# A change to a kernel

A Trainium2 kernel in Tile for eight cores. Each change is traced through the code before it is run; then its result is given, and at the end why.

## The inputs

From the reference program:

~~~python
kernel_name = 'mk_adaln_d1_jaxref_r4_969ac7'
_drawn_inputs = setup_float32
def setup_float32(seed: int=0):
    np.random.seed(seed)
    _w = jnp.asarray
    def _L0_attn_setup():
        import jax, jax.numpy as jnp
        import numpy as np
        HIDDEN = 512
        NUM_HEADS = 16
        HEAD_DIM = HIDDEN // NUM_HEADS
        RANK = 64
        BATCH = 1
        SEQ = 512
        key = jax.random.key(0)
        k1, k2, k3, k4, k5 = jax.random.split(key, 5)
        s_in = 0.02
        return {'hidden_states': jax.random.normal(k1, (BATCH, SEQ, HIDDEN), jnp.float32), 'Wq': jax.random.normal(k2, (RANK, HIDDEN), jnp.float32) * s_in, 'Wk': jax.random.normal(k3, (RANK, HIDDEN), jnp.float32) * s_in, 'Wv': jax.random.normal(k4, (HIDDEN, HIDDEN), jnp.float32) * s_in, 'Wo': jax.random.normal(k5, (HIDDEN, HIDDEN), jnp.float32) * s_in}
    _L0_attn_in = _L0_attn_setup()
    def _L0_ffn_setup():
        import math
        import jax, jax.numpy as jnp
        import numpy as np
        DIM = 512
        RANK = 8
        B, T = (4, 1024)
        def _orthogonal(key, n):
            a = jax.random.normal(key, (n, n), dtype=jnp.float32)
            q, r = jnp.linalg.qr(a)
            q = q * jnp.sign(jnp.diagonal(r))[None, :]
            return q
        key = jax.random.key(0)
        kx, kf = jax.random.split(key)
        x = jax.random.normal(kx, (B, T, DIM), dtype=jnp.float32)
        fkeys = jax.random.split(kf, RANK)
        factors = jnp.stack([_orthogonal(fkeys[r], DIM) * (r + 1) ** (-0.5) for r in range(RANK)])
        bias = jnp.zeros((DIM,), dtype=jnp.float32)
        return {'x': x, 'factors': factors, 'bias': bias}
    _L0_ffn_in = _L0_ffn_setup()
    _L0_c = _w((lambda *s: np.random.randn(*s).astype(np.float32) * 0.05)(4, 512))
    _L0_wmod = _w((lambda *s: np.random.randn(*s).astype(np.float32) * 0.05)(512, 6 * 512) * 512 ** (-0.5))
    _d = {'L0_attn_hidden_states': _L0_attn_in['hidden_states'], 'L0_attn_Wq': _L0_attn_in['Wq'], 'L0_attn_Wk': _L0_attn_in['Wk'], 'L0_attn_Wv': _L0_attn_in['Wv'], 'L0_attn_Wo': _L0_attn_in['Wo'], 'L0_ffn_factors': _L0_ffn_in['factors'], 'L0_ffn_bias': _L0_ffn_in['bias'], 'L0_c': _L0_c, 'L0_wmod': _L0_wmod}
    _x0 = _d['L0_attn_hidden_states']
    _d['L0_attn_hidden_states'] = jax.random.normal(jax.random.fold_in(jax.random.key(0), 1), (4, 1024, 512), dtype=_x0.dtype)
    del _x0
    return _d
def setup_float32(seed=0):
    import zlib
    import numpy as np
    out = dict(_drawn_inputs(seed))
    spreads = {'L0_ffn_bias': (0.0, 0.877)}
    factors = {'L0_attn_Wq': 7.96, 'L0_attn_Wk': 7.449, 'L0_attn_Wv': 7.243, 'L0_attn_Wo': 7.234}
    for name, (base, spread) in spreads.items():
        noise = np.random.default_rng([zlib.crc32(name.encode()), seed]).standard_normal(out[name].shape)
        drawn = base * np.exp(spread * noise) if base else spread * noise
        out[name] = jnp.asarray(drawn.astype(out[name].dtype))
    for name, factor in factors.items():
        out[name] = (out[name] * factor).astype(out[name].dtype)
    return out
def setup_inputs():
    return {k: jnp.asarray(v).astype(jnp.bfloat16) for k, v in setup_float32(0).items()}
~~~

## The kernel

This version passes the check below.

~~~python
from concourse import bass, mybir
from concourse.libnrt import (
    PhysicalAddress,
    get_dma_mask_from_physical,
    logical_to_physical_core_id,
)
from concourse.kernels.custom_comms.operand import DstId, remote_transfer
from concourse.masks import make_identity
F32 = mybir.dt.float32
BF16 = mybir.dt.bfloat16
F16 = mybir.dt.float16
ALU = mybir.AluOpType
ACTF = mybir.ActivationFunctionType
ET = mybir.EngineType
AX = mybir.AxisListType
P = 128
D = 512
EPS = 1e-5
MAX_SCALE = 64.0
def input_shard_spec():
    cores = ("core_a", "core_b", "hbm")
    return {
        "L0_attn_hidden_states": (("core_a", "core_b"), "hbm", None),
        "L0_attn_Wo": (("core_b", "hbm"), None),
        "L0_ffn_factors": (None, ("core_b", "hbm"), None),
        "L0_wmod": (None, cores),
    }
class Route:
    def __init__(self, arm):
        self.arm = arm
        self.rank = arm.logical % 8
        self.first = arm.logical - self.rank
    def phys(self, rank):
        return logical_to_physical_core_id(self.first + rank, self.arm.node_id_4)
    def mask(self, rank):
        return get_dma_mask_from_physical(self.arm.pa.phys, self.phys(rank))
    def mask_between(self, src, dst):
        return get_dma_mask_from_physical(self.phys(src), self.phys(dst))
    def dst(self, rank):
        pa = PhysicalAddress.from_phys(self.phys(rank))
        return DstId(rid=pa.rid, pnc=pa.pnc)
    def die_masks(self):
        first = self.rank - self.rank % 4
        taken, res = 0, {}
        for k in sorted(
            range(first, first + 4), key=lambda k: (bin(self.mask(k)).count("1"), k)
        ):
            free = self.mask(k) & ~taken
            mine = [e for e in range(16) if free >> e & 1][:4]
            assert len(mine) == 4
            res[k] = sum(1 << e for e in mine)
            taken |= res[k]
        return res
def arms(tc, engines):
    for arm in tc.SwitchCoreId(engines, n=256):
        yield Route(arm)
def kernel(tc, ins, outs):
    nc = tc.nc
    with (
        tc.sbuf_pool(name="const", bufs=1) as cp,
        tc.sbuf_pool(name="work", bufs=2) as wp,
        tc.psum_pool(name="ps", bufs=1) as pp,
        tc.manual_schedule(
            engines={ET.PE, ET.Activation, ET.DVE, ET.Pool, ET.SP}
        ),
    ):
        build(tc, nc, ins, outs[0], cp, wp, pp)
def build(tc, nc, ins, out, cp, wp, pp):
    def ps(tag, shape, dt, name):
        return pp.tile(shape, dt, name=name, tag=tag)
    def sb(shape, dt, name):
        return cp.tile(shape, dt, name=name)
    c_sb = sb([4, D], BF16, "c_sb")
    x_sb = sb([P, 4, D], BF16, "x_sb")
    wm_sb = sb([P, 4, 384], BF16, "wm_sb")
    wqk_sb = sb([P, D], BF16, "wqk_sb")
    wo_sb = sb([P, D], BF16, "wo_sb")
    wv_sb = sb([P, 4, D], BF16, "wv_sb")
    f_sb = sb([P, 8, D], BF16, "f_sb")
    bias_sb = sb([P, D], BF16, "bias_sb")
    x_in = ins["L0_attn_hidden_states"]
    nc.scalar.dma_start(out=c_sb[:], in_=ins["L0_c"][:, :])
    nc.sync.dma_start(out=x_sb[:, 0, :], in_=x_in[0, 0:P, :])
    nc.sync.dma_start(
        out=wm_sb[:], in_=ins["L0_wmod"][:, :].rearrange("(t p) c -> p t c", p=P)
    )
    for t in range(1, 4):
        nc.sync.dma_start(out=x_sb[:, t, :], in_=x_in[0, t * P : (t + 1) * P, :])
    nc.sync.dma_start(out=wqk_sb[0:64, :], in_=ins["L0_attn_Wq"][:, :])
    nc.sync.dma_start(out=wqk_sb[64:128, :], in_=ins["L0_attn_Wk"][:, :])
    nc.sync.dma_start(out=wo_sb[:], in_=ins["L0_attn_Wo"][:, :])
    for h in range(2):
        nc.sync.dma_start(
            out=wv_sb[:, :, h * 256 : (h + 1) * 256],
            in_=ins["L0_attn_Wv"][:, h * 256 : (h + 1) * 256].rearrange("(t p) d -> p t d", p=P),
        )
    id_b = sb([P, P], BF16, "id_b")
    id_h = sb([P, P], F16, "id_h")
    ones_row = sb([1, P], F16, "ones_row")
    ones_col = sb([P, 1], BF16, "ones_col")
    ones_sq = sb([P, P], BF16, "ones_sq")
    mhalf = sb([P, 4], F32, "mhalf")
    wake = sb([1, 1], F32, "wake")
    make_identity(nc, id_b[:])
    nc.vector.memset(wake[:], 0.0)
    nc.vector.memset(ones_row[:], 1.0)
    nc.vector.memset(ones_col[:], 1.0)
    nc.vector.memset(mhalf[:], -0.5)
    nc.vector.memset(ones_sq[:], 1.0)
    nc.scalar.activation(wake[:], wake[:], ACTF.Exp)
    nc.vector.tensor_copy(id_h[:], id_b[:])
    zeros = sb([P, D], BF16, "zeros")
    nc.vector.memset(zeros[:], 0.0)
    def spin(n):
        for _ in range(n):
            nc.tensor.matmul(idle_ps[:], lhsT=id_b[:], rhs=zeros[:], start=True, stop=True)
    def load_factors(lo, hi):
        nc.vector.memset(f_sb[0:1, lo:hi, 0:1], 0.0)
        for g in range(lo, hi, 2):
            nc.sync.dma_start(
                out=f_sb[:, g : g + 2, :],
                in_=ins["L0_ffn_factors"][g : g + 2, :, :].rearrange("r d e -> d r e"),
            )
    mrow = sb([1, 3072], F16, "mrow")
    grow = sb([8, 384], BF16, "grow")
    wvo = sb([P, 4, 4, P], BF16, "wvo")
    fsum = sb([P, 4, D], BF16, "fsum")
    ka = [sb([65, D], F16, f"ka{h}") for h in range(2)]
    vp = [sb([P, 4, D], BF16, f"vp{h}") for h in range(2)]
    recv = sb([P, 8, 4, D], BF16, "recv")
    qa = sb([65, D], F16, "qa")
    kb = sb([P, D], F16, "kb")
    q2 = sb([P, D], F16, "q2")
    for h in range(2):
        nc.vector.memset(ka[h][64:65, :], MAX_SCALE)
    idle_ps = ps("x", [P, D], F32, "idle_ps")
    shared = [mrow, grow, wvo, fsum, ka[1], kb, vp[1], recv]
    with tc.collective(
        replica_groups=[list(range(8))], shared_outs=[s[:] for s in shared], sems=18
    ) as cc:
        s_mod, s_g, s_wvo, s_f, s_k = cc.sems[0:5]
        s_v = cc.sems[5:8]
        s_o = cc.sems[8:17]
        s_l = cc.sems[17]
        spin(3)
        ct_ps = ps("r", [P, 4, 4], BF16, "ct_ps")
        for t in range(4):
            nc.tensor.transpose(
                ct_ps[:, t, :], c_sb[:, t * P : (t + 1) * P], id_b[0:4, 0:4]
            )
        ce = sb([P, 4, 4], F32, "ce")
        sct = sb([P, 4, 4, 2], BF16, "sct")
        nc.scalar.activation(ce[:], ct_ps[:], ACTF.Exp, scale=-1.0)
        st = sb([P, 4, 6], F32, "st")
        ag = sb([P, 4, 2], F32, "ag")
        rstd = sb([P, 4], F32, "rstd")
        ve = sb([P, 4], F32, "ve")
        xn = sb([P, 4, D], F16, "xn")
        xt = sb([P, 4, D], F16, "xt")
        def stats(t):
            nc.vector.bn_stats(st[:, t, :], x_sb[:, t, :])
            nc.vector.bn_aggr(ag[:, t, :], st[:, t, :])
        def rsq(sl):
            nc.vector.tensor_scalar_add(ve[:, sl], ag[:, sl, 1], EPS)
            nc.gpsimd.tensor_tensor(
                out=rstd[:, sl], in0=ve[:, sl], in1=mhalf[:, sl], op=ALU.pow
            )
        def norm(t):
            nc.vector.tensor_scalar(
                out=xn[:, t, :], in0=x_sb[:, t, :], scalar1=ag[:, t, 0:1],
                scalar2=rstd[:, t : t + 1], op0=ALU.subtract, op1=ALU.mult,
            )
        def xpose(t, tag, eng):
            tp = ps(tag, [P, 4, P], F16, f"tp{t}")
            for dt in range(4):
                nc.tensor.transpose(tp[:, dt, :], xn[:, t, dt * P : (dt + 1) * P], id_h[:])
            o = xt[:, :, t * P : (t + 1) * P]
            if eng is nc.scalar:
                nc.scalar.copy(o, tp[:])
            else:
                nc.vector.tensor_copy(o, tp[:])
        stats(0)
        nc.vector.tensor_scalar_add(ce[:], ce[:], 1.0)
        nc.vector.reciprocal(ce[:], ce[:])
        for k in range(2):
            nc.vector.tensor_tensor(out=sct[:, :, :, k], in0=ct_ps[:], in1=ce[:], op=ALU.mult)
        spin(2)
        m_ps = ps("y", [8, 384], F32, "m_ps")
        for t in range(4):
            nc.tensor.matmul(
                m_ps[:], lhsT=sct[:, t, :, :].rearrange("p b k -> p (b k)"),
                rhs=wm_sb[:, t, :], start=t == 0, stop=t == 3,
            )
        spin(2)
        nc.vector.bn_stats(st[:, 1, :], x_sb[:, 1, :])
        nc.vector.bn_stats(st[:, 2, :], x_sb[:, 2, :])
        nc.vector.bn_aggr(ag[:, 1, :], st[:, 1, :])
        rsq(slice(0, 2))
        load_factors(0, 8)
        nc.vector.bn_stats(st[:, 3, :], x_sb[:, 3, :])
        nc.vector.bn_aggr(ag[:, 2, :], st[:, 2, :])
        mv = sb([8, 384], F16, "mv")
        mg = sb([8, 384], BF16, "mg")
        nc.scalar.copy(mv[:], m_ps[:])
        nc.scalar.copy(mg[:], m_ps[:])
        for src, dst, sem, to in (
            (mv, mrow, s_mod, "R S c -> S () (R c)"), (mg, grow, s_g, "R S c -> S R c")
        ):
            inc = cc.remote_dma_broadcast_einops(
                dst[:], src[:], remote_sem=sem, rearrange=to
            )
            cc.wait_inc(sem, inc, acquire=[dst[:]])
        nc.vector.bn_aggr(ag[:, 3, :], st[:, 3, :])
        rsq(slice(2, 4))
        wot = sb([P, 4, P], BF16, "wot")
        wot_ps = ps("s", [P, 4, P], BF16, "wot_ps")
        for ft in range(4):
            nc.tensor.transpose(wot_ps[:, ft, :], wo_sb[:, ft * P : (ft + 1) * P], id_b[:])
        nc.scalar.copy(wot[:], wot_ps[:])
        wqkt = sb([P, 4, P], BF16, "wqkt")
        wq_ps = ps("r", [P, 4, P], BF16, "wq_ps")
        for t in range(4):
            nc.tensor.transpose(wq_ps[:, t, :], wqk_sb[:, t * P : (t + 1) * P], id_b[:])
        nc.scalar.copy(wqkt[:], wq_ps[:])
        norm(0)
        norm(1)
        wvo_ps = ps("y", [P, 4, P], F32, "wvo_ps")
        def fuse(dts):
            for dt in dts:
                for ft in range(4):
                    nc.tensor.matmul(
                        wvo_ps[:, dt, :], lhsT=wv_sb[:, ft, dt * P : (dt + 1) * P],
                        rhs=wot[:, ft, :], start=ft == 0, stop=ft == 3,
                    )
        one = ones_row[0:1, 0:1]
        mc_ps = ps("r", [P, 4, 4], F32, "mc_ps")
        def columns(k, ch, row, unit):
            for t in range(4):
                o = ch * D + t * P
                nc.tensor.matmul(
                    mc_ps[:, k, t : t + 1], lhsT=row[0:1, o : o + P], rhs=unit,
                    start=True, stop=True,
                )
        fuse((0, 1))
        xpose(0, "t", nc.scalar)
        norm(2)
        norm(3)
        xpose(1, "o", nc.scalar)
        columns(0, 1, mrow, one)
        columns(1, 0, mrow, one)
        fuse((2, 3))
        mcol = sb([P, 4, 4], F32, "mcol")
        msh = sb([P, 4], F16, "msh")
        nc.vector.tensor_scalar_add(mcol[:, 0, :], mc_ps[:, 0, :], 1.0)
        nc.vector.tensor_copy(msh[:], mc_ps[:, 1, :])
        nc.vector.tensor_copy(mcol[:, 1, :], mc_ps[:, 1, :])
        wvo_my = sb([P, 4, P], BF16, "wvo_my")
        nc.scalar.copy(wvo_my[:], wvo_ps[:])
        def send(pairs):
            for rt in arms(tc, [ET.Pool]):
                for to, src, dst, sem in pairs:
                    if to == "die":
                        masks = rt.die_masks()
                    else:
                        masks = {rt.rank ^ 1: rt.mask(rt.rank ^ 1)}
                    cc.remote_dma_fused(
                        [
                            remote_transfer(
                                dst_ids=[rt.dst(k)], dma_engine_mask=masks[k],
                                remote_sem=sem.sem, src=src, dst=dst(rt),
                            )
                            for k in masks
                        ]
                    )
        send([("die", wvo_my[:], lambda rt: wvo[:, rt.rank % 4, :, :], s_wvo)])
        cc.wait_inc(s_wvo, 16, acquire=[wvo[:]])
        wqm = sb([P, 4, P], F16, "wqm")
        for t in range(4):
            nc.vector.tensor_scalar(
                out=wqm[:, t, :], in0=wqkt[:, t, :], scalar1=mcol[:, 0, t : t + 1],
                scalar2=None, op0=ALU.mult,
            )
        qb_ps = ps("s", [P, 1], F32, "qb_ps")
        for t in range(4):
            nc.tensor.matmul(
                qb_ps[:], lhsT=wqkt[:, t, :], rhs=msh[:, t : t + 1], start=t == 0, stop=t == 3
            )
        qb = sb([P, 1], F32, "qb")
        nc.vector.tensor_copy(qb[:], qb_ps[:])
        xpose(2, "x", nc.vector)
        xpose(3, "t", nc.scalar)
        gs = sb([8, 384], BF16, "gs")
        ga = sb([8, 384], BF16, "ga")
        qk_ps = [ps(tag, [P, 256], F32, f"qk_ps{tag}") for tag in ("o", "y")]
        def queries(h):
            for dt in range(4):
                nc.tensor.matmul(
                    qk_ps[h][:], lhsT=wqm[:, dt, :], rhs=xt[:, dt, h * 256 : (h + 1) * 256],
                    start=dt == 0, stop=dt == 3,
                )
        queries(0)
        columns(2, 4, mrow, one)
        columns(3, 3, mrow, one)
        queries(1)
        ht = sb([P, 4, D], F16, "ht")
        def mod(dt):
            nc.vector.tensor_scalar(
                out=ht[:, dt, :], in0=xt[:, dt, :], scalar1=mcol[:, 0, dt : dt + 1],
                scalar2=mcol[:, 1, dt : dt + 1], op0=ALU.mult, op1=ALU.add,
            )
        g_bc = [sb([P, D], BF16, f"g_bc{k}") for k in range(2)]
        def evac_act(dst, lo, h, to=0):
            nc.scalar.activation(
                dst[to : to + 64, h * 256 : (h + 1) * 256], qk_ps[h][lo : lo + 64, :], ACTF.Identity,
                bias=qb[lo : lo + 64, :],
            )
        def evac_dve(dst, lo, h):
            nc.vector.tensor_scalar(
                out=dst[0:64, h * 256 : (h + 1) * 256], in0=qk_ps[h][lo : lo + 64, :],
                scalar1=qb[lo : lo + 64, :], scalar2=None, op0=ALU.add,
            )
        def mod_act(dt):
            nc.scalar.activation(
                ht[:, dt, :], xt[:, dt, :], ACTF.Identity, bias=mcol[:, 1, dt : dt + 1],
                scale=mcol[:, 0, dt : dt + 1],
            )
        evac_act(ka[0], 64, 0)
        nc.vector.tensor_scalar(
            out=gs[:], in0=grow[:], scalar1=0.0, scalar2=-0.5, op0=ALU.is_ge, op1=ALU.add
        )
        nc.vector.tensor_tensor(out=ga[:], in0=grow[:], in1=gs[:], op=ALU.mult)
        nc.vector.tensor_scalar(
            out=ga[:], in0=ga[:], scalar1=0.125, scalar2=4.0, op0=ALU.max, op1=ALU.mult
        )
        nc.vector.tensor_tensor(out=ga[:], in0=ga[:], in1=gs[:], op=ALU.mult)
        def gate_rows(k, ch):
            first = ch * D // 384
            cut = 384 * (first + 1) - ch * D
            nc.sync.dma_start(
                out=g_bc[k][:, 0:cut],
                in_=ga[first : first + 1, 384 - cut :].unsqueeze(1).to_broadcast([1, P, cut]),
            )
            nc.sync.dma_start(
                out=g_bc[k][:, cut:],
                in_=ga[first + 1 : first + 2, 0 : D - cut].unsqueeze(1).to_broadcast([1, P, D - cut]),
            )
        gate_rows(0, 2)
        f2 = sb([P, 2, D], F16, "f2")
        nc.vector.tensor_tensor(
            out=f2[:], in0=f_sb[:, 0:2, :], in1=f_sb[:, 2:4, :], op=ALU.add
        )
        mod(0)
        mod_act(3)
        evac_dve(ka[0], 64, 1)
        send(
            [
                ("peer", ka[0][0:64, :], lambda rt: ka[1][0:64, :], s_k),
                ("peer", ka[0][0:64, :], lambda rt: kb[64:128, :], s_k),
            ]
        )
        cc.wait_inc(s_k, 32, acquire=[ka[1][0:64, :], kb[64:128, :]])
        nc.vector.memset(bias_sb[0:1, 0:1], 0.0)
        nc.sync.dma_start(
            out=bias_sb[:], in_=ins["L0_ffn_bias"][:].unsqueeze(0).to_broadcast([P, D])
        )
        gate_rows(1, 5)
        mod(1)
        mod_act(2)
        evac_act(qa, 0, 0)
        evac_act(qa, 0, 1)
        evac_act(q2, 0, 0, 64)
        evac_act(q2, 0, 1, 64)
        for k, add in ((2, 1.0), (3, 0.0)):
            nc.vector.tensor_scalar(
                out=mcol[:, k, :], in0=mc_ps[:, k, :], scalar1=add, scalar2=8.0 ** -0.5,
                op0=ALU.add, op1=ALU.mult,
            )
        cbsb = sb([P, 4, P], F16, "cbsb")
        def cb_rows():
            nc.gpsimd.tensor_scalar(
                out=cbsb[:, :, 0:64], in0=mcol[:, 2, :].unsqueeze(2).to_broadcast([P, 4, 64]),
                scalar1=1.0 / D, scalar2=None, op0=ALU.mult,
            )
            nc.gpsimd.tensor_copy(
                cbsb[:, :, 64:128], mcol[:, 3, :].unsqueeze(2).to_broadcast([P, 4, 64])
            )
        f_my = sb([P, D], BF16, "f_my")
        f_ps = ps("x", [P, D], F32, "f_ps")
        for g in range(4, 6):
            nc.tensor.matmul(f_ps[:], lhsT=id_b[:], rhs=f_sb[:, g, :], start=g == 4, stop=False)
        for g in range(2):
            nc.tensor.matmul(f_ps[:], lhsT=id_h[:], rhs=f2[:, g, :], start=False, stop=False)
        for g in range(6, 8):
            nc.tensor.matmul(f_ps[:], lhsT=id_b[:], rhs=f_sb[:, g, :], start=False, stop=g == 7)
        v_t = {}
        def project(t, dts=range(4)):
            if t not in v_t:
                v_t[t] = ps("tyxr"[t], [P, 4, P], F32, f"v_ps{t}")
            for dt in dts:
                nc.tensor.matmul(
                    v_t[t][:], lhsT=ht[:, dt, t * P : (t + 1) * P], rhs=wvo[:, :, dt, :],
                    start=dt == 0, stop=dt == 3,
                )
        def values(t):
            if t not in v_t:
                project(t)
            nc.vector.tensor_tensor(
                out=vp[0][:, t, :], in0=v_t[t][:].rearrange("p a b -> p (a b)"), in1=g_bc[0][:],
                op=ALU.mult,
            )
        def send_values(ts, sem):
            send(
                [("peer", vp[0][:, t, :], (lambda rt, t=t: vp[1][:, t, :]), sem) for t in ts]
            )
            cc.wait_inc(sem, 16 * len(ts), acquire=[vp[1][:, t, :] for t in ts])
        s_t = {}
        nms, pts, o_t, r_t, x2s, x2bs, rs2s, h2s = {}, {}, {}, {}, {}, {}, {}, {}
        def scores(i):
            s_ps = ps("s", [P, 2, D], F32, f"s_ps{i}")
            for h, (q, k, rows) in enumerate(
                ((qa, ka[0], slice(0, 64)), (q2, kb, slice(64, 128)))
            ):
                nc.tensor.matmul(
                    s_ps[:, h, :], lhsT=q[rows, i * P : (i + 1) * P], rhs=k[rows, :],
                    start=True, stop=True,
                )
            s_t[i] = s_ps
        def row_max(i):
            nm = nms[i] = wp.tile([P, 1], BF16, name="nm")
            nc.vector.tensor_reduce(
                out=nm[:], in_=s_t[i][:], axis=AX.XY, op=ALU.max, negate=True
            )
        def shift(i):
            rows = s_t[i][:, 0, 0:P]
            nc.tensor.matmul(
                rows, lhsT=nms[i][:].to_broadcast([P, P]), rhs=id_b[:], start=True, stop=True
            )
            nc.scalar.mul(qa[64:65, i * P : (i + 1) * P], rows[0:1, :], 1.0 / MAX_SCALE)
        def probs(i):
            t_ps = ps("t", [P, 8, P], F32, f"t_ps{i}")
            for jt in range(8):
                nc.tensor.matmul(
                    t_ps[:, jt, :], lhsT=ka[jt // 4][:, (jt % 4) * P : (jt % 4 + 1) * P],
                    rhs=qa[:, i * P : (i + 1) * P], start=True, stop=True,
                )
            pt = wp.tile([P, 8, P], BF16, name="pt")
            nc.scalar.activation(pt[:], t_ps[:], ACTF.Exp)
            pts[i] = pt
        rinvs = {}
        def row_sum(i):
            r_ps = ps("x", [P, 1], F32, f"r_ps{i}")
            for jt in range(8):
                nc.tensor.matmul(
                    r_ps[:], lhsT=pts[i][:, jt, :], rhs=ones_col[:], start=jt == 0, stop=jt == 7
                )
            rinvs[i] = wp.tile([P, 1], F32, name="rinv")
            nc.vector.reciprocal(rinvs[i][:], r_ps[:])
        def attend(i, jts, cols=None):
            if (i, cols) not in o_t:
                tag = "s" if cols == 1 else "or"[i % 2]
                o_t[i, cols] = ps(tag, [P, D], F32, f"o_ps{i}_{cols}")
            sl = slice(0, D) if cols is None else slice(cols * 256, cols * 256 + 256)
            for jt in jts:
                nc.tensor.matmul(
                    o_t[i, cols][:, sl], lhsT=pts[i][:, jt, :], rhs=vp[jt // 4][:, jt % 4, sl],
                    start=jt == 0, stop=jt == 7,
                )
        def resid(i, cols=None):
            sl = slice(0, D) if cols is None else slice(cols * 256, cols * 256 + 256)
            if i not in x2s:
                x2s[i] = wp.tile([P, D], F16, name="x2", bufs=3)
            nc.vector.scalar_tensor_tensor(
                out=x2s[i][:, sl], in0=o_t[i, cols][:, sl], scalar=rinvs[i][:],
                in1=x_sb[:, i, sl], op0=ALU.mult, op1=ALU.add,
            )
        st2s = {}
        def stats2(i, parts=1):
            if i not in st2s:
                st2s[i] = wp.tile([P, 2, 6], F32, name="st2")
            ag2 = wp.tile([P, 2], F32, name="ag2")
            ve2 = wp.tile([P, 1], F32, name="ve2")
            rs2 = wp.tile([P, 1], F32, name="rs2")
            if parts == 1:
                nc.vector.bn_stats(st2s[i][:, 0, :], x2s[i][:])
            else:
                nc.vector.bn_stats(st2s[i][:, 1, :], x2s[i][:, 256:512])
            nc.vector.bn_aggr(ag2[:], st2s[i][:, 0:parts, :])
            nc.vector.tensor_scalar_add(ve2[:], ag2[:, 1:2], EPS)
            nc.gpsimd.tensor_tensor(out=rs2[:], in0=ve2[:], in1=mhalf[:, 0:1], op=ALU.pow)
            rs2s[i] = rs2
        def rest(i, cols=slice(0, D)):
            if i not in x2bs:
                x2bs[i] = wp.tile([P, D], F32, name="x2b", bufs=3)
            nc.gpsimd.tensor_tensor(
                out=x2bs[i][:, cols], in0=x2s[i][:, cols], in1=b1_bc[:, cols], op=ALU.add
            )
        def turn(i, dts=range(4), tag="x"):
            t2 = ps(tag, [P, 4, P], F16, f"t2_{i}_{dts[0]}")
            if i not in h2s:
                h2s[i] = wp.tile([P, 4, P], F16, name="h2")
            lo, hi = dts[0], dts[-1] + 1
            for dt in dts:
                nc.tensor.transpose(t2[:, dt, :], x2s[i][:, dt * P : (dt + 1) * P], id_h[:])
            nc.scalar.copy(h2s[i][:, lo:hi, :], t2[:, lo:hi, :])
        outr = out[:, :, :].rearrange("b (h t p) d -> (b h) t p d", h=2, t=4)
        def mix(i, y, dts, cols=slice(0, D)):
            for dt in dts:
                nc.tensor.matmul(
                    y[:, cols], lhsT=h2s[i][:, dt, :], rhs=fc[:, dt, cols],
                    start=dt == 0, stop=dt == 3,
                )
        def finish(i, y, cols=slice(0, D)):
            nc.vector.scalar_tensor_tensor(
                out=recv[:, 0, i, cols], in0=y[:, cols], scalar=rs2s[i][:],
                in1=x2bs[i][:, cols], op0=ALU.mult, op1=ALU.add,
            )
        def gather(i, parts, local=None, after=None):
            for rt in arms(tc, [ET.Pool]):
                for cols, sems in parts if rt.rank else ():
                    sem = sems[rt.rank // 4 if len(sems) == 2 else 0]
                    cc.remote_dma_fused(
                        [
                            remote_transfer(
                                dst_ids=[rt.dst(0)], dma_engine_mask=rt.mask(0),
                                remote_sem=sem.sem, src=recv[:, 0, i, cols],
                                dst=recv[:, rt.rank, i, cols],
                            )
                        ],
                        local_sem=local,
                    )
                if rt.rank and after:
                    j, sem = after
                    cc.wait_inc(
                        sem, bin(rt.mask(0)).count("1"),
                        acquire_for_writing=[recv[:, 0, j, :]], block_collective=True,
                    )
        def store(pieces):
            for rt in arms(tc, [ET.Pool, ET.SP]):
                for i, cols, sem, lo, hi in () if rt.rank else pieces:
                    first = max(lo, 1)
                    n = sum(bin(rt.mask_between(s, 0)).count("1") for s in range(first, hi))
                    cc.wait_inc(sem, n, acquire=[recv[:, first:hi, i, cols]])
                    nc.sync.dma_start(
                        out=outr[lo:hi, i, :, cols].rearrange("r p d -> p r d"),
                        in_=recv[:, lo:hi, i, cols],
                    )
        def ffn(i, sems):
            y = ps("y", [P, D], F32, f"y_ps{i}")
            mix(i, y, range(4))
            finish(i, y)
            gather(i, [(full, sems)])
        full, left, right = slice(0, D), slice(0, 256), slice(256, D)
        fg = sb([P, 4, D], BF16, "fg")
        fs = sb([P, 4, D], BF16, "fs")
        fc = sb([P, 4, D], BF16, "fc")
        cm = sb([P, D], BF16, "cm")
        bb = sb([P, D], F32, "bb")
        bg = sb([P, D], F32, "bg")
        b1_bc = sb([P, D], F32, "b1_bc")
        def gain(t):
            if t == 0:
                nc.scalar.mul(fs[:, t, :], fg[:, t, :], mcol[:, 2, t : t + 1])
            else:
                nc.vector.tensor_scalar(
                    out=fs[:, t, :], in0=fg[:, t, :], scalar1=mcol[:, 2, t : t + 1],
                    scalar2=None, op0=ALU.mult,
                )
        nc.scalar.copy(f_my[:], f_ps[:])
        send([("die", f_my[:], lambda rt: fsum[:, rt.rank % 4, :], s_f)])
        cc.wait_inc(s_f, 16, acquire=[fsum[:]])
        cb_rows()
        project(0)
        scores(0)
        row_max(0)
        project(1)
        values(0)
        project(2, (0, 1))
        shift(0)
        project(2, (2,))
        probs(0)
        project(2, (3,))
        values(1)
        send_values([0, 1], s_v[0])
        values(2)
        send_values([2], s_v[1])
        scores(1)
        row_max(1)
        project(3)
        values(3)
        send_values([3], s_v[2])
        nc.gpsimd.tensor_tensor(out=bg[:], in0=bias_sb[:], in1=g_bc[1][:], op=ALU.mult)
        row_sum(0)
        nc.vector.tensor_tensor(
            out=fg[:], in0=fsum[:], in1=g_bc[1][:].unsqueeze(1).to_broadcast([P, 4, D]),
            op=ALU.mult,
        )
        attend(0, (0, 1, 2))
        shift(1)
        gain(0)
        attend(0, (4, 5))
        probs(1)
        gain(1)
        gain(2)
        gain(3)
        attend(0, (6, 3, 7))
        cm_ps = ps("y", [P, D], F32, "cm_ps")
        for t in range(4):
            nc.tensor.matmul(
                cm_ps[:], lhsT=cbsb[:, t, :], rhs=fg[:, t, :], start=t == 0, stop=t == 3
            )
        resid(0)
        stats2(0)
        scores(2)
        nc.scalar.copy(cm[0:64, :], cm_ps[0:64, :])
        nc.scalar.copy(cm[64:128, :], cm_ps[0:64, :])
        nc.scalar.copy(bb[0:64, :], cm_ps[64:128, :])
        nc.scalar.copy(bb[64:128, :], cm_ps[64:128, :])
        nc.gpsimd.tensor_tensor(out=b1_bc[:], in0=bb[:], in1=bg[:], op=ALU.add)
        rest(0)
        row_sum(1)
        row_max(2)
        nc.vector.tensor_tensor(
            out=fc[:], in0=fs[:], in1=cm[:].unsqueeze(1).to_broadcast([P, 4, D]),
            op=ALU.subtract,
        )
        attend(1, (0, 1, 2))
        turn(0)
        attend(1, (3, 4))
        shift(2)
        attend(1, (5,))
        probs(2)
        ffn(0, s_o[0:1])
        attend(1, (6, 7))
        resid(1)
        rest(1)
        scores(3)
        row_sum(2)
        row_max(3)
        stats2(1)
        attend(2, (0, 1, 2))
        turn(1)
        attend(2, (3, 4))
        shift(3)
        attend(2, (5,))
        probs(3)
        ffn(1, s_o[1:3])
        store([(0, full, s_o[0], 0, 8)])
        attend(2, (6, 7))
        resid(2)
        rest(2)
        row_sum(3)
        stats2(2)
        attend(3, range(6), 0)
        turn(2)
        attend(3, range(6, 8), 0)
        attend(3, range(3), 1)
        resid(3, 0)
        st2s[3] = wp.tile([P, 2, 6], F32, name="st2")
        nc.vector.bn_stats(st2s[3][:, 0, :], x2s[3][:, left])
        y_2 = ps("y", [P, D], F32, "y_2")
        mix(2, y_2[:], range(4))
        finish(2, y_2[:])
        rest(3, left)
        gather(2, [(full, s_o[3:5])], s_l)
        store([(1, full, s_o[1], 0, 4), (1, full, s_o[2], 4, 8)])
        turn(3, range(0, 2))
        attend(3, range(3, 8), 1)
        resid(3, 1)
        rest(3, right)
        stats2(3, 2)
        y_l = ps("t", [P, 2, D], F32, "y_l")
        y_r = ps("o", [P, D], F32, "y_r")
        mix(3, y_l[:, 0, :], range(0, 2), left)
        mix(3, y_r[:], range(0, 2), right)
        turn(3, range(2, 4), "r")
        mix(3, y_l[:, 0, :], range(2, 4), left)
        mix(3, y_r[:], range(2, 4), right)
        finish(3, y_l[:, 0, :], left)
        finish(3, y_r[:], right)
        gather(3, [(left, s_o[5:7]), (right, s_o[7:9])], after=(2, s_l))
        store(
            [
                (2, full, s_o[3], 0, 4), (2, full, s_o[4], 4, 8),
                (3, left, s_o[5], 0, 4), (3, right, s_o[7], 0, 4),
                (3, left, s_o[6], 4, 8), (3, right, s_o[8], 4, 8),
            ]
        )
~~~

## The check

Each version is built for the chip and then run in the instruction-level simulator with its race detector on. The run must end, and the outputs must be finite and agree with the reference within bounds. A version can fail by a data race, a semaphore race, a deadlock, NaN or inf, wrong values, a read of memory that it has not written, or a refusal by the build. The simulator fills memory that was never written with NaN and refuses most reads of bytes that still belong to an earlier tile. Tile gives a tile its slot at its first write; tiles of one tag take their slots in the order in which the code first writes them, while other ready work may be reordered; a deadlock over slots is found when the kernel is built.

## Change 1, to the kernel above

~~~diff
--- before.py
+++ after.py
@@ -457,7 +457,7 @@
             nc.vector.reciprocal(rinvs[i][:], r_ps[:])
         def attend(i, jts, cols=None):
             if (i, cols) not in o_t:
-                tag = "s" if cols == 1 else "or"[i % 2]
+                tag = "or"[cols] if i == 2 else "st"[cols] if i == 3 else "or"[i]
                 o_t[i, cols] = ps(tag, [P, D], F32, f"o_ps{i}_{cols}")
             sl = slice(0, D) if cols is None else slice(cols * 256, cols * 256 + 256)
             for jt in jts:
@@ -474,8 +474,11 @@
                 in1=x_sb[:, i, sl], op0=ALU.mult, op1=ALU.add,
             )
         st2s = {}
+        def first_half(i):
+            st2s[i] = wp.tile([P, 2, 6], F32, name="st2")
+            nc.vector.bn_stats(st2s[i][:, 0, :], x2s[i][:, 0:256])
         def stats2(i, parts=1):
-            if i not in st2s:
+            if parts == 1:
                 st2s[i] = wp.tile([P, 2, 6], F32, name="st2")
             ag2 = wp.tile([P, 2], F32, name="ag2")
             ve2 = wp.tile([P, 1], F32, name="ve2")
@@ -636,46 +639,52 @@
         scores(3)
         row_sum(2)
         row_max(3)
+        attend(2, range(6), 0)
+        turn(1)
+        attend(2, (6, 7), 0)
+        resid(2, 0)
+        attend(2, (0, 1), 1)
+        shift(3)
+        attend(2, (2,), 1)
+        turn(2, range(0, 2))
+        probs(3)
         stats2(1)
-        attend(2, (0, 1, 2))
-        turn(1)
-        attend(2, (3, 4))
-        shift(3)
-        attend(2, (5,))
-        probs(3)
+        first_half(2)
+        rest(2, left)
         ffn(1, s_o[1:3])
         store([(0, full, s_o[0], 0, 8)])
-        attend(2, (6, 7))
-        resid(2)
-        rest(2)
+        attend(2, range(3, 8), 1)
+        resid(2, 1)
+        rest(2, right)
         row_sum(3)
-        stats2(2)
-        attend(3, range(6), 0)
-        turn(2)
-        attend(3, range(6, 8), 0)
-        attend(3, range(3), 1)
+        stats2(2, 2)
+        attend(3, range(5), 0)
+        turn(2, range(2, 4))
+        y_2 = ps("y", [P, D], F32, "y_2")
+        mix(2, y_2[:], range(0, 2))
+        attend(3, (5, 6), 0)
+        mix(2, y_2[:], range(2, 4))
+        attend(3, (7,), 0)
+        finish(2, y_2[:])
         resid(3, 0)
-        st2s[3] = wp.tile([P, 2, 6], F32, name="st2")
-        nc.vector.bn_stats(st2s[3][:, 0, :], x2s[3][:, left])
-        y_2 = ps("y", [P, D], F32, "y_2")
-        mix(2, y_2[:], range(4))
-        finish(2, y_2[:])
-        rest(3, left)
+        first_half(3)
         gather(2, [(full, s_o[3:5])], s_l)
         store([(1, full, s_o[1], 0, 4), (1, full, s_o[2], 4, 8)])
+        rest(3, left)
+        attend(3, range(6), 1)
         turn(3, range(0, 2))
-        attend(3, range(3, 8), 1)
+        attend(3, (6, 7), 1)
         resid(3, 1)
         rest(3, right)
         stats2(3, 2)
-        y_l = ps("t", [P, 2, D], F32, "y_l")
+        y_l = ps("r", [P, D], F32, "y_l")
         y_r = ps("o", [P, D], F32, "y_r")
-        mix(3, y_l[:, 0, :], range(0, 2), left)
+        mix(3, y_l[:], range(0, 2), left)
         mix(3, y_r[:], range(0, 2), right)
-        turn(3, range(2, 4), "r")
-        mix(3, y_l[:, 0, :], range(2, 4), left)
+        turn(3, range(2, 4), "s")
+        mix(3, y_l[:], range(2, 4), left)
         mix(3, y_r[:], range(2, 4), right)
-        finish(3, y_l[:, 0, :], left)
+        finish(3, y_l[:], left)
         finish(3, y_r[:], right)
         gather(3, [(left, s_o[5:7]), (right, s_o[7:9])], after=(2, s_l))
         store(
~~~

### Trace

1. Hunks in the diff's order.
- `attend`: the PSUM tag becomes "o"/"r" for row 2 by `cols`, "s"/"t" for row 3 by `cols`, and "o"/"r" for rows 0/1.
- `first_half(i)` is new. It makes `st2s[i]` and fills part 0 from columns 0:256. `stats2` now makes a tile only when `parts == 1`.
- Row 2 is split into two column halves: `attend`, `resid`, `turn` and `rest`. `stats2(1)` moves behind `probs(3)`.
- `mix(2)` is split in two and interleaved with `attend(3, ..., 0)`.
- `rest(3, left)` moves behind `gather(2)` and `store(1)`.
- `y_l` goes from tag "t" `[P, 2, D]` to tag "r" `[P, D]`. The second `turn(3)` goes from "r" to "s".

2. PSUM space. "s" holds `[P, 2, D]` F32, 4 KiB or 2 banks. "t" holds `[P, 8, P]` F32, also 2 banks. "x", "y", "r" and "o" hold one bank each. The total is 8 of 8. The new `[P, D]` F32 tiles are 2 KiB and the F16 `t2` is 1 KiB, so no tag's maximum grows.

3. Does `"or"[cols]` ever index with None? Calls for rows 2 and 3 now always pass 0 or 1, and rows 0 and 1 take `"or"[i]`. `o_t[2, None]` is never read, because `resid(2, 0)` and `resid(2, 1)` replace `resid(2)`. Indexing is sound.

4. Slot order on "o": `o_ps0_None`, `o_ps2_0`, `y_r`. The last reader of `o_ps0_None` is `resid(0)`, far earlier. The last reader of `o_ps2_0` is `resid(2, 0)`, and `y_r` is first written after `stats2(3, 2)`. No cycle arises there.

5. Slot order on "r": `v_ps3`, `o_ps1_None`, `o_ps2_1`, `y_l`. `o_ps1_None` ends at `resid(1)`, which stands before `scores(3)`; `attend(2, (0, 1), 1)` comes later. `o_ps2_1` ends at `resid(2, 1)`, before `attend(3, range(5), 0)`; `y_l` is written long after that.

6. Slot order on "s": `s_ps3`, `o_ps3_0`, `t2_3_2`. `s_ps3` is read by `row_max(3)`, then rewritten and read in `shift(3)`, which ends with `nc.scalar.mul(qa[64:65, ...`. `attend(3, range(5), 0)` follows, so the PE waits only on an ACT instruction that is already queued. `t2_3_2` needs `resid(3, 0)`, which stands before `gather(2)`.

7. Slot order on "t": `t_ps3`, then `o_ps3_1`. `t_ps3` is released by the Exp in `probs(3)`. The first write of `o_ps3_1` is `attend(3, range(6), 1)`, which needs `pts[3]` from that same Exp anyway.

8. Slot order on "x": `r_ps2`, `t2_1_0`, `t2_2_0`, `r_ps3`, `t2_2_2`, `t2_3_0`. Each is freed by a DVE reciprocal or an ACT copy. Does any freeing instruction sit behind something that waits for the next tile?
- ACT runs: copy of turn(1), mul of shift(3), copy of turn(2) low half, Exp(3), copy of turn(2) high half.
- DVE runs: reciprocal(2), row_max(3), resid(2,0), stats2(1), bn_stats of first_half(2), finish(1), resid(2,1), reciprocal(3), stats2(2,2), finish(2), resid(3,0).
- PE runs: attend(2,0..5,0), turn(1), attend(2,6..7,0), attend(2,0..1,1), shift(3), attend(2,2,1), turn(2) low, probs(3), mix(1), attend(2,3..7,1), row_sum(3), attend(3,0..4,0), turn(2) high.
Every dependence points to an earlier entry of another queue. For example, turn(2) low needs resid(2,0), which needs attend(2,7,0), and both precede it. The chain is acyclic.

9. Accumulation groups. `start=jt == 0, stop=jt == 7`. Row 2 column 0 runs 0..5 then 6,7. Row 2 column 1 runs 0,1 then 2 then 3..7. Row 3 column 0 runs 0..4, then 5,6, then 7. Row 3 column 1 runs 0..5 then 6,7. Each index occurs once, zero first and seven last.
Can an interleaved start clear an open group's bits? The Trainium skill's PSUM page says a first matmul clears bits over the whole 2 KiB bank in the quadrants written. While `o_ps2_1` (bank r) is open, starts go to s (shift), x (turn), t (probs) and y (mix(1)). While `o_ps3_0` (first bank of s) is open, starts go to x and y. While `y_2` is open, only jt 5 and 6 go to s, and neither is a start. While `o_ps3_1` (t) is open, turn(3) writes x. While `y_l` and `y_r` are open, in r and o, turn(3) writes s. No open bank is touched by another group.

10. Statistics of row 2. `first_half(2)` writes `st2s[2][:, 0, :]` from `x2s[2][:, 0:256]`, filled by `resid(2, 0)`. `stats2(2, 2)` skips the allocation, writes part 1 from 256:512 after `resid(2, 1)`, and aggregates 0:2. Both halves have 256 elements, so the merge gives the full-row mean and variance. Would rows 0 and 1 find a tile? They come in with `parts` 1, which allocates. Row 3 calls `first_half(3)` before `stats2(3, 2)`. Nothing unwritten is read.

11. Work-pool rings.
- `st2`, two slots: order 0, 1, 2, 3. `st2s[2]` takes the slot of `st2s[0]`, whose bn_aggr is done; `st2s[3]` takes that of `st2s[1]`, aggregated in `stats2(1)` ahead of it on DVE.
- `h2`, two slots: `h2s[2]` takes the slot of `h2s[0]`, last read by mix(0) in `ffn(0)`, which stands before `scores(3)`. `h2s[3]` takes that of `h2s[1]`, last read in `ffn(1)`, before turn(3).
- `rinv`: `rinvs[3]` takes the slot of `rinvs[1]`, last read by `resid(1)`.
- `rs2`: `rs2s[2]` follows `finish(0)` and `rs2s[3]` follows `finish(1)`.
- `x2` and `x2b`, three slots: row 3 reuses row 0's, whose readers end at turn(0), rest(0) and finish(0).

12. Early turn(2). `turn(2, range(0, 2))` transposes columns 0:256 of `x2s[2]`, exactly what `resid(2, 0)` wrote. The second call reads 256:512, after `resid(2, 1)`. The copies fill `h2s[2][:, 0:2, :]` and `[:, 2:4, :]`; mix over dts 0,1 then 2,3 reads each after its copy, with start at 0 and stop at 3.

13. Pool queue. New order: pow(1), rest(2,left), gather(1), store(0), rest(2,right), pow(2), gather(2), store(1), rest(3,left), rest(3,right), pow(3), gather(3). Could rest(2,left) hold up gather(1) in a cycle? It needs only resid(2,0), which stands on DVE before finish(1); finish(1) needs pow(1), which is ahead of rest(2,left). finish(2) needs both rest(2) halves and pow(2), all in front of gather(2). Closed.
Across cores: rank 0's store(1), if it stalls Pool, waits only for gather(1) of ranks 1 to 7. Those need peers' values, all sent long before. rest(3,left) behind it delays rank 0's finish(3) without feeding any sender.

14. Semaphores. The order of gathers and stores, the `s_o` indices, `s_l`, and the `after=(2, s_l)` wait are unchanged. `recv[:, 0, 2, :]` is still written whole by `finish(2, y_2[:])` before `gather(2)`.

15. Operands of `y_l`. `mix(3, y_l[:], ..., left)` and `finish(3, y_l[:], left)` index a 2-D `[P, D]` view by `[:, 0:256]`, the form `y_r[:]` already has. Each `resid` half has one PSUM input, `o_t`, with `x_sb` in SBUF. The GpSimd `rest` halves read SBUF only, as the rule barring GpSimd from PSUM demands.

16. Weighing. No fault was met. The riskiest new access is `o_ps3_0` in the slot of the scores, "s"; it is closed by `nc.scalar.mul(qa[64:65, ...` in `shift(3)`, the last reader of `s_ps3`, standing before it. Next is the reuse of "r" by `y_l`, closed by `resid(2, 1)`. The forecast is a pass, with leftover doubt about builder details in the cross-core part that are not printed.

Verdict before the run: it passes the check (chance of passing: 90 in 100).

### Result

The version passed the check.

## Why change 1 passed

A near version deadlocked:

~~~text
concourse.bass_interp.DeadlockException: Deadlock detected!
Tile o_ps2_1_2853 (needed by I-2854, InstMatmult from kernel.py::464) is waiting for a slot of tag 's' of pool 'ps' (bufs=1); all of that tag's slots are held by s_ps3_2819.
If the tiles on a line above must be live at the same time, raise bufs= for their tag or give some of them another tag.
Core 0, ins I-2855, InstMatmult from kernel.py::464 deadlocked waiting for instruction I-2854, InstMatmult from kernel.py::464 to start in instruction I-2855
Core 0, ins I-2856, InstMatmult from kernel.py::435 deadlocked waiting for instruction I-2855, InstMatmult from kernel.py::464 to start in instruction I-2856
[cut]
~~~

From that version to this one:

~~~diff
--- before.py
+++ after.py
@@ -458,5 +458,5 @@
         def attend(i, jts, cols=None):
             if (i, cols) not in o_t:
-                tag = "os"[cols] if i == 2 else "rt"[cols] if i == 3 else "or"[i]
+                tag = "or"[cols] if i == 2 else "st"[cols] if i == 3 else "or"[i]
                 o_t[i, cols] = ps(tag, [P, D], F32, f"o_ps{i}_{cols}")
             sl = slice(0, D) if cols is None else slice(cols * 256, cols * 256 + 256)
@@ -678,12 +678,12 @@
         rest(3, right)
         stats2(3, 2)
-        y_l = ps("s", [P, 2, D], F32, "y_l")
+        y_l = ps("r", [P, D], F32, "y_l")
         y_r = ps("o", [P, D], F32, "y_r")
-        mix(3, y_l[:, 0, :], range(0, 2), left)
+        mix(3, y_l[:], range(0, 2), left)
         mix(3, y_r[:], range(0, 2), right)
-        turn(3, range(2, 4), "r")
-        mix(3, y_l[:, 0, :], range(2, 4), left)
+        turn(3, range(2, 4), "s")
+        mix(3, y_l[:], range(2, 4), left)
         mix(3, y_r[:], range(2, 4), right)
-        finish(3, y_l[:, 0, :], left)
+        finish(3, y_l[:], left)
         finish(3, y_r[:], right)
         gather(3, [(left, s_o[5:7]), (right, s_o[7:9])], after=(2, s_l))
~~~

The easiest place to break is the row-2 right half. `attend(2, (0, 1), 1)` is issued before `shift(3)`, so its new tile `o_ps2_1` is first written while `s_ps3` is still needed. `shift(3)` rewrites a corner of those scores on the PE and reads it in `nc.scalar.mul(qa[64:65, ...`.

The line that keeps this right is `"or"[cols] if i == 2`. It puts `o_ps2_1` on "r", whose previous tile `o_ps1_None` ends at `resid(1)`, issued before `scores(3)`. The next tile on "s" is then `o_ps3_0`, first written after `shift(3)`.

The near version had `"os"[cols] if i == 2`. Its message says `o_ps2_1_2853`, needed by I-2854, waits for tag 's', held by `s_ps3_2819`. I-2855 (same source line as I-2854) and then I-2856 queue behind; I-2856, at line 435, is the matmul of `shift(3)`: in the printed code the matmul of `shift` stands 29 lines above that of `attend`, line 464. The slot's release needs an instruction behind the one that waits for the slot: a cycle on the in-order PE queue. The rule comes from the message and from the order in the code: with one slot per tag, a new tile's first write must follow, on its engine's queue, every instruction of that queue on which the old tile's release depends. With "s" going to row 3, `y_l` moves to "r", free after `resid(2, 1)`.

The trace in hindsight. The forecast was right. Step 5 decided it: `o_ps2_1` takes "r" after `resid(1)`, which stands before `scores(3)`. Step 6 closes the counterpart, `o_ps3_0` on "s" behind `shift(3)`. The recount agrees: 2 + 2 + 4 × 1 = 8 banks, row-2 and row-3 indices 0 to 7 once each per half, and the Pool order as printed.

Step 16 ranks `o_ps3_0` first and leaves out `o_ps2_1`, the tile on which the near version stuck. Step 13's hedge "if it stalls Pool" is settled by the tools: a default `cc.wait_inc` executes nothing and holds no engine. The pass settles step 16's cross-core doubt for the checker only; on a chip, not run.

To carry over. When a reordered kernel starts a new PSUM tile ahead of an old tile's last PE use, check for a tag with one slot that the old tile's release does not depend on any PE instruction issued behind the new tile's first write.
